# A change to a kernel

A Trainium2 kernel in Tile for eight cores. Each change is traced through the code before it is run; then its result is given, and at the end why.

## The inputs

From the reference program:

~~~python
kernel_name = 'mk_conv_preact_d2_conv_nhwc768_c8d5a5'
~~~

The reference program's inputs, by name, type and shape, before any split over the cores:

~~~text
x: bfloat16 [4, 32, 32, 768]
L0_conv_Wq: bfloat16 [768, 768]
L0_conv_bq: bfloat16 [768]
L0_conv_Wk: bfloat16 [768, 768]
L0_conv_bk: bfloat16 [768]
L0_conv_Wv: bfloat16 [768, 768]
L0_conv_bv: bfloat16 [768]
L0_conv_Wp: bfloat16 [768, 768]
L0_conv_bp: bfloat16 [768]
L0_conv_rel_h: bfloat16 [63, 64]
L0_conv_rel_w: bfloat16 [63, 64]
L1_conv_qkv_w: bfloat16 [2304, 768]
L1_conv_out_w: bfloat16 [768, 768]
~~~

## The kernel

This version passes the check below.

~~~python
from contextlib import ExitStack
import numpy as np
import ml_dtypes
import concourse.tile as tile
from concourse import bass, mybir
from concourse.libnrt import PhysicalAddress, get_dma_mask_from_physical, logical_to_physical_core_id
BF = mybir.dt.bfloat16
F32 = mybir.dt.float32
ALU = mybir.AluOpType
ACTF = mybir.ActivationFunctionType
ENG = mybir.EngineType
C = 768
NC = 6
HD = 64
OWN, HALO = 512, 96
MY = OWN + HALO
T = 1024
BIG = -30000.0
BIGD = 2.0 ** 60
def input_shard_spec():
    return {}
def _slot_rows(h):
    if h == 0:
        return list(range(32))
    return list(range(16, 32)) + [13, 14, 15] + list(range(0, 13))
def _tables():
    sel_h = np.zeros((2, 63, 1024), np.float32)
    for h in range(2):
        rho = _slot_rows(h)
        for s in range(32):
            for j in range(32):
                sel_h[h, rho[s] - rho[j] + 31, s * 32 + j] = 1
    sel_w = np.zeros((63, 1024), np.float32)
    for s in range(32):
        for j in range(32):
            sel_w[s - j + 31, s * 32 + j] = 1
    onehot = np.zeros((64, 1024), np.float32)
    for s in range(32):
        for w in range(32):
            onehot[s, s * 32 + w] = 1
            onehot[32 + w, s * 32 + w] = 1
    mask = np.zeros((2, 64, 512), np.float32)
    for h in range(2):
        rho = _slot_rows(h)
        for s in range(16):
            ci = min(max(rho[s], 3), 28)
            for w in range(32):
                cj = min(max(w, 3), 28)
                for j in range(32):
                    if abs(rho[j] - ci) > 3:
                        mask[h, j, s * 32 + w] = BIG
                    if abs(j - cj) > 3:
                        mask[h, 32 + j, s * 32 + w] = BIG
    ind = np.zeros((768, 32), np.float32)
    ind[np.arange(768), np.arange(768) // 24] = 1
    return sel_h, sel_w, onehot, mask, ind
def kernel(tc, ins, outs):
    nc = tc.nc
    out = outs[0].rearrange("b h w c -> (b h w) c")
    xf = ins["x"].rearrange("b h w c -> (b h w) c")
    bf = lambda a: np.ascontiguousarray(a).astype(ml_dtypes.bfloat16)
    sel_h, sel_w, onehot, mask, ind = _tables()
    selh_d = nc.inline_tensor(bf(sel_h), "c_selh")
    selw_d = nc.inline_tensor(bf(sel_w), "c_selw")
    oh_d = nc.inline_tensor(bf(onehot), "c_oh")
    mask_d = nc.inline_tensor(bf(mask), "c_mask")
    ident_d = nc.inline_tensor(bf(np.eye(128)), "c_ident")
    half = ind[0:384, 0:16]
    avg_d = nc.inline_tensor(bf((half @ half.T).reshape(3, 128, 384).transpose(1, 0, 2)), "c_avg")
    ones_np = np.ones((128, 2, 64), np.float32)
    ones_np[96:, 1] = 0
    ones_d = nc.inline_tensor(bf(ones_np), "c_ones")
    gather = [nc.dram_tensor(f"gather_buf{i}", [8, n, C], BF) for i, n in enumerate((128, 128, 128, 64, 64))]
    pid = nc.partition_id(engines=[ENG.SP, ENG.Activation])
    h = pid % 2
    G = [list(range(8))]
    with ExitStack() as es:
        con = es.enter_context(tc.sbuf_pool(name="con", bufs=1))
        ident = con.tile([128, 128], BF, name="ident")
        ones = con.tile([128, 2, 64], BF, name="ones")
        avg = con.tile([128, 3, 384], BF, name="avg")
        bq_b = con.tile([128, 3], BF, name="bq_b")
        bk_b = con.tile([128, 3], BF, name="bk_b")
        bp_b = con.tile([128, 6], BF, name="bp_b")
        bvl = con.tile([128, 6], BF, name="bvl")
        bias_f = con.tile([128, 12], F32, name="bias_f")
        eps = con.tile([128, 1], F32, name="eps")
        flg = con.tile([128, 36], F32, name="flg")
        tiny = con.tile([128, 1], F32, name="tiny")
        zt = con.tile([128, 288], BF, name="zt")
        xT = con.tile([128, NC, T], BF, name="xT")
        wp = con.tile([128, NC, C], BF, name="wp")
        OT = con.tile([128, 3, T], BF, name="OT")
        OTr = [con.tile([128, OWN], BF, name=f"OTr{p}") for p in range(3)]
        OTh = [con.tile([128, HALO], BF, name=f"OTh{p}") for p in range(3)]
        wtall = con.tile([128, 8, 6, 384], BF, name="wtall")
        st_mine = [con.tile([128, 3, 2], F32, name=f"st_mine{i}") for i in range(2)]
        st_peer = [con.tile([128, 3, 2], F32, name=f"st_peer{i}") for i in range(2)]
        cc = es.enter_context(tc.collective(
            replica_groups=G, sems=15,
            shared_outs=[t[:] for t in OTr + OTh] + [wtall[:], st_peer[0][:], st_peer[1][:]] + [g[:, :, :] for g in gather]))
        S_W, S_O, S_ST, S_G, S_H = 0, 1, 4, 6, 11
        def arm_info(arm, to):
            r = arm.logical % 8
            tp = logical_to_physical_core_id(arm.logical - r + to, arm.node_id_4)
            pa = PhysicalAddress.from_phys(tp)
            mask_ = get_dma_mask_from_physical(int(arm) % 128, tp)
            return dict(pid=pa.pnc, routing_id=pa.rid, dma_engine_mask=mask_), bin(mask_).count("1")
        ei = 0
        def evac(out_, in_, bias=None, scale=None, eng=None):
            nonlocal ei
            if eng is None:
                eng = "va"[ei % 2] if not (bias is not None and scale is not None) else "v"
                ei += 1
            if eng == "v":
                if bias is None and scale is None:
                    nc.vector.tensor_copy(out_, in_)
                elif scale is None:
                    nc.vector.tensor_scalar(out_, in_, bias, None, ALU.add)
                elif bias is None:
                    nc.vector.tensor_scalar(out_, in_, scale, None, ALU.mult)
                else:
                    nc.vector.tensor_scalar(out_, in_, bias, scale, ALU.add, ALU.mult)
            else:
                if bias is None:
                    if scale is None:
                        nc.scalar.copy(out_, in_)
                    else:
                        nc.scalar.mul(out_, in_, scale)
                else:
                    nc.scalar.activation(out_, in_, ACTF.Identity, bias=bias)
        def mm64(o, lhsT, rhs, start, stop, **kw):
            m = o.shape[0]
            for a in range(0, m, 64):
                b = min(a + 64, m)
                nc.tensor.matmul(o[a:b], lhsT=lhsT[:, a:b], rhs=rhs, start=start, stop=stop, **kw)
        def bank():
            return psm.tile([128, 512], F32, name="pa", tag="a")
        def bank2():
            return psm.tile([128, 2, 512], F32, name="pss", tag="s")
        def bank_o():
            return psm.tile([128, 512], F32, name="po", tag="o")
        keep = es.enter_context(ExitStack())
        sb0 = keep.enter_context(tc.sbuf_pool(name="sb0", bufs=1))
        QA = sb0.tile([128, 6, T], BF, name="QA")
        KA = sb0.tile([128, 6, T], BF, name="KA")
        VA = sb0.tile([128, 8, 384], BF, name="VA")
        sbp = keep.enter_context(tc.sbuf_pool(name="sbp", bufs=4))
        tr = keep.enter_context(ExitStack())
        sbx = tr.enter_context(tc.sbuf_pool(name="sbx", bufs=1))
        xn = sbx.tile([128, NC, T], BF, name="xn")
        wq = sbx.tile([128, NC, 384], BF, name="wq")
        wk = sbx.tile([128, NC, 384], BF, name="wk")
        wv = sbx.tile([128, NC, 384], BF, name="wv")
        wnat = sbx.tile([128, 3, C], BF, name="wnat")
        wts = sbx.tile([128, 6, 384], BF, name="wts")
        Rh = sbx.tile([128, 32, 32], BF, name="Rh")
        Rw = sbx.tile([128, 32, 32], BF, name="Rw")
        selh = sbx.tile([63, 1024], BF, name="selh")
        selw = sbx.tile([63, 1024], BF, name="selw")
        relh = sbx.tile([63, 2, 64], BF, name="relh")
        relw = sbx.tile([63, 2, 64], BF, name="relw")
        xnat = [sbx.tile([128, C], BF, name=f"xnat{t}") for t in range(8)]
        nc.gpsimd.memset(zt[:], 0.0)
        with tc.manual_schedule(engines={ENG.SP, ENG.Activation, ENG.Pool}):
            nc.scalar.dma_start(out=ident[:], in_=ident_d[:, :])
            nc.gpsimd.dma_start(out=ones[:], in_=ones_d[:, :, :])
            for arm in tc.SwitchCoreId([ENG.SP, ENG.Activation], n=128):
                r = arm.logical % 8
                rows = [r // 2 * 32 + q for q in _slot_rows(r % 2)]
                for t in range(8):
                    eng = nc.sync if t % 2 else nc.scalar
                    rt = rows[4 * t:4 * t + 4]
                    k0 = 0
                    while k0 < 4:
                        k1 = k0 + 1
                        while k1 < 4 and rt[k1] == rt[k1 - 1] + 1:
                            k1 += 1
                        eng.dma_start(out=xnat[t][32 * k0:32 * k1, :], in_=xf[32 * rt[k0]:32 * (rt[k0] + k1 - k0), :])
                        k0 = k1
            nc.scalar.preload_act_table_set("natural_log_exp_and_others")
            for i in range(2):
                nc.gpsimd.dma_start(out=relw[:, i, :], in_=ins["L0_conv_rel_w"][:, :])
                nc.gpsimd.dma_start(out=relh[:, i, :], in_=ins["L0_conv_rel_h"][:, :])
            nc.gpsimd.dma_start(out=selw[:], in_=selw_d[:, :])
            nc.gpsimd.dma_start(out=avg[:], in_=avg_d[:, :, :])
            nc.sync.dma_start(out=selh[:], in_=selh_d[bass.ds(h, 1), :, :].rearrange("o p f -> (o p) f"))
            wsl = lambda n: ins[n][:, bass.ds(h * 384, 384)].rearrange("(c p) f -> p c f", p=128)
            nc.sync.dma_start(out=wq[:], in_=wsl("L0_conv_Wq"))
            for arm in tc.SwitchCoreId([ENG.SP], n=128):
                r = arm.logical % 8
                if r < 6:
                    srcw = ins["L1_conv_qkv_w"][r * 384:(r + 1) * 384, :]
                else:
                    srcw = ins["L1_conv_out_w"][(r - 6) * 384:(r - 5) * 384, :]
                nc.sync.dma_start(out=wnat[:], in_=srcw.rearrange("(b p) d -> p b d", p=128))
            nc.sync.dma_start(out=wk[:], in_=wsl("L0_conv_Wk"))
            nc.sync.dma_start(out=wv[:], in_=wsl("L0_conv_Wv"))
            for par in range(2):
                o = KA[:].rearrange("p (a b) t -> p a b t", b=2)[64 * (1 - par):64 * (1 - par) + 64, :, par, :]
                for a in range(3):
                    nc.sync.dma_start(out=o[:, a, :], in_=oh_d[:, :])
            wpr = ins["L0_conv_Wp"]
            nc.sync.dma_start(out=wp[:, 0:3, :], in_=wpr[bass.ds(h * 384, 384), :].rearrange("(c p) f -> p c f", p=128))
            nc.sync.dma_start(out=wp[:, 3:6, :], in_=wpr[bass.ds(384 - h * 384, 384), :].rearrange("(c p) f -> p c f", p=128))
            with nc.allow_non_contiguous_dma("small bias loads"):
                vec = lambda n, o, l: ins[n][bass.ds(o, l)].rearrange("(c p) -> p c", p=128)
                nc.scalar.dma_start(out=bq_b[:], in_=vec("L0_conv_bq", h * 384, 384))
                nc.scalar.dma_start(out=bk_b[:], in_=vec("L0_conv_bk", h * 384, 384))
                nc.sync.dma_start(out=bvl[:, 0:3], in_=vec("L0_conv_bv", h * 384, 384))
                nc.sync.dma_start(out=bvl[:, 3:6], in_=vec("L0_conv_bv", 384 - h * 384, 384))
                nc.gpsimd.dma_start(out=bp_b[:], in_=ins["L0_conv_bp"].rearrange("(c p) -> p c", p=128))
        nc.gpsimd.memset(eps[:], 1e-5)
        nc.gpsimd.memset(flg[:], 0.0)
        nc.gpsimd.memset(tiny[:], 1.0 / BIGD)
        class Norm:
            def __init__(self, name, n, c0):
                self.n, self.c0 = n, c0
                self.hl = con.tile([128, 2, n, 2], BF, name=f"hl{name}")
                self.g = con.tile([128, n, 2], F32, name=f"g{name}")
                self.t = con.tile([128, n], F32, name=f"t{name}")
                self.r = con.tile([128, n], F32, name=f"r{name}")
                self.nb = con.tile([128, n], F32, name=f"nb{name}")
            def sums(self, ps, src):
                hl = self.hl
                nc.vector.tensor_copy(hl[:, 0], src)
                nc.vector.tensor_sub(hl[:, 1], src, hl[:, 0])
                for co in range(self.n):
                    near = [(k, ci) for k in range(2) for ci in range(self.n) if ci // 3 == co // 3 and abs(ci - co) < 2]
                    for k, ci in near:
                        mm64(ps[:, co, :], avg[:, ci % 3, co % 3 * 128:(co % 3 + 1) * 128], hl[:, k, ci, :], (k, ci) == near[0], (k, ci) == near[-1], skip_group_check=True)
            def rstd(self):
                g, t, r = self.g, self.t, self.r
                nc.vector.tensor_mul(t[:], g[:, :, 0], g[:, :, 0])
                nc.vector.tensor_sub(t[:], g[:, :, 1], t[:])
                nc.scalar.activation(t[:], t[:], ACTF.Ln, bias=eps[:])
                nc.scalar.activation(r[:], t[:], ACTF.Exp, scale=-0.5)
                nc.vector.scalar_tensor_tensor(self.nb[:], g[:, :, 0], -1.0, r[:], ALU.mult, ALU.mult)
            def scale(self, c):
                k = c - self.c0
                return self.r[:, k:k + 1], self.nb[:, k:k + 1]
        n0 = Norm("n0", 6, 0)
        ms = es.enter_context(ExitStack())
        ps0 = ms.enter_context(tc.psum_pool(name="ps0", bufs=1))
        sb_sq = ms.enter_context(tc.sbuf_pool(name="sbsq", bufs=8))
        ms.enter_context(tc.manual_schedule(engines={ENG.PE, ENG.DVE, ENG.Activation}))
        xps = [[ps0.tile([128, 2, 512], BF, name=f"xps{hf}{j}") for j in range(3)] for hf in range(2)]
        csum = ps0.tile([128, 6, 2], F32, name="csum")
        nc.tensor.matmul(csum[:].rearrange("p c k -> p (c k)"), lhsT=zt[:, 0:128], rhs=zt[:, 0:12], start=True, stop=False, skip_group_check=True)
        xsq = [sb_sq.tile([128, C], BF, name="xsq") for _ in range(8)]
        def x_sums(t):
            for c in range(NC):
                cs = slice(c * 128, c * 128 + 128)
                nc.tensor.matmul(csum[:, c, 0:1], lhsT=xnat[t][:, cs], rhs=ones[:, 0, 0:1], start=False, stop=t == 7, skip_group_check=True)
                nc.tensor.matmul(csum[:, c, 1:2], lhsT=xsq[t][:, cs], rhs=ones[:, 0, 0:1], start=False, stop=t == 7, skip_group_check=True)
        for t in range(8):
            nc.vector.tensor_mul(xsq[t][:], xnat[t][:], xnat[t][:])
        for hf in range(2):
            for t in range(4 * hf, 4 * hf + 4):
                for c in range(NC):
                    nc.tensor.transpose(xps[hf][c // 2][:, c % 2, (t % 4) * 128:(t % 4 + 1) * 128], xnat[t][:, c * 128:(c + 1) * 128], ident[:])
                if t:
                    x_sums(t - 1)
            for j in range(3):
                nc.scalar.copy(xT[:, 2 * j:2 * j + 2, hf * 512:hf * 512 + 512], xps[hf][j][:])
        x_sums(7)
        gps = ps0.tile([128, 6, 2], F32, name="gps")
        n0.sums(gps, csum[:])
        nc.vector.tensor_scalar(n0.g[:], gps[:], 1.0 / (24 * T), None, ALU.mult)
        n0.rstd()
        for c in range(NC):
            sc, sh = n0.scale(c)
            if c in (1, 4):
                nc.scalar.activation(xn[:, c, :], xT[:, c, :], ACTF.Identity, bias=sh, scale=sc)
            else:
                nc.vector.tensor_scalar(xn[:, c, :], xT[:, c, :], sc, sh, ALU.mult, ALU.add)
        nc.vector.tensor_copy(bias_f[:, 0:3], bq_b[:])
        nc.vector.tensor_copy(bias_f[:, 3:6], bk_b[:])
        ms.close()
        psx = es.enter_context(ExitStack())
        psm = psx.enter_context(tc.psum_pool(name="psm", bufs=2, reuse_waits="tile"))
        def gather_weights():
            for c in range(NC):
                ps = psm.tile([128, 384], BF, name="pswt", tag="o")
                for b in range(3):
                    nc.tensor.transpose(ps[:, b * 128:(b + 1) * 128], wnat[:, b, c * 128:(c + 1) * 128], ident[:])
                evac(wts[:, c, :], ps[:])
            return cc.remote_dma_broadcast_einops(
                wtall[:].rearrange("p r c f -> p r (c f)"), wts[:].rearrange("p c f -> p (c f)"),
                remote_sem=cc.sems[S_W], repeat="R p f -> S p R f")
        late = [None]
        def qk_half(w, p, i, dst, bias0, scale, ps=None):
            if ps is None:
                ps = bank()[:]
            for c in range(NC):
                mm64(ps, w[:, c, p * 128:(p + 1) * 128], xn[:, c, i * 512:(i + 1) * 512], c == 0, c == NC - 1)
            for par in range(2):
                pr = slice(64 * par, 64 * par + 64)
                evac(dst[pr, 2 * p + par, i * 512:(i + 1) * 512], ps[pr, :], bias_f[pr, bias0 + p:bias0 + p + 1], scale, late[0])
        def v_tile(t):
            ps = bank()
            for c in range(NC):
                mm64(ps[:, 0:384], xn[:, c, t * 128:(t + 1) * 128], wv[:, c, :], c == 0, c == NC - 1)
            evac(VA[:, t, :], ps[:, 0:384])
        def rel_bias(p, i, ps=None):
            if ps is None:
                ps = bank()[:]
            pq = ps.rearrange("p (s w) -> p s w", w=32)
            for k in range(32):
                for par in range(2):
                    src = slice(64 * par, 64 * par + 64)
                    d0 = 64 * (1 - par)
                    q = QA[:, 2 * p + par, i * 512:(i + 1) * 512].rearrange("p (s w) -> p s w", w=32)
                    nc.tensor.matmul(pq[d0 + 32:d0 + 64, :, k], lhsT=Rw[src, k, :], rhs=q[src, :, k], start=True, stop=True, skip_group_check=True)
                    if k % 2 == 0:
                        s = k // 2
                        nc.tensor.matmul(pq[d0:d0 + 32, s, :], lhsT=Rh[src, 16 * i + s, :], rhs=q[src, s, :], start=True, stop=True, skip_group_check=True)
            for par in range(2):
                d = slice(64 * (1 - par), 64 * (1 - par) + 64)
                evac(QA[d, 2 * p + par, i * 512:(i + 1) * 512], ps[d, :], eng=late[0])
        t2 = bank2()
        qk_half(wq, 0, 1, QA, 0, None, t2[:, 0, :])
        qk_half(wk, 0, 0, KA, 3, 0.125)
        for sel, rel, R in ((selw, relw, Rw), (selh, relh, Rh)):
            for i in range(2):
                ps = bank_o()
                mm64(ps[:], rel[:].rearrange("t i c -> t (i c)"), sel[:, i * 512:(i + 1) * 512], True, True)
                evac(R[:].rearrange("p s j -> p (s j)")[:, i * 512:(i + 1) * 512], ps[:])
        rel_bias(0, 1, bank_o()[:])
        qk_half(wk, 0, 1, KA, 3, 0.125)
        inc_w = gather_weights()
        def inverse(pd, dst, fcol):
            nc.vector.tensor_scalar(dst, pd, BIGD, None, ALU.min, ALU.max, accum_out=flg[:, 2 * fcol:2 * fcol + 1])
            nc.scalar.activation(dst, dst, ACTF.Ln, bias=tiny[:])
            nc.scalar.activation(dst, dst, ACTF.Exp, scale=-1.0, accum_out=flg[:, 2 * fcol + 1:2 * fcol + 2])
        def bias_p():
            bps = psm.tile([128, 6], F32, name="psbp", tag="a")
            for m in range(NC):
                for c in range(NC):
                    nc.tensor.matmul(bps[:, m:m + 1], lhsT=wp[:, c, m * 128:(m + 1) * 128], rhs=bvl[:, c:c + 1], start=c == 0, stop=c == NC - 1)
            nc.vector.tensor_add(bias_f[:, 6:12], bps[:], bp_b[:])
        L1 = {}
        def open_l1():
            tr.close()
            sb1 = keep.enter_context(tc.sbuf_pool(name="sb1", bufs=1, reuse_waits="tile"))
            QA1 = L1["QA1"] = sb1.tile([128, 12, OWN], BF, name="QA1")
            KA1 = L1["KA1"] = sb1.tile([128, 12, 640], BF, name="KA1")
            VA1 = L1["VA1"] = sb1.tile([128, 5, 768], BF, name="VA1")
            L1["x1"] = sb1.tile([128, NC, MY], BF, name="x1")
            L1["x1n"] = sb1.tile([128, NC, 640], BF, name="x1n")
            nc.gpsimd.memset(L1["x1n"][:, :, MY:640], 0.0)
            nc.gpsimd.memset(KA1[:, :, MY:640], 0.0)
            for par in range(2):
                pr = slice(64 * (1 - par), 64 * (1 - par) + 64)
                for a in range(6):
                    nc.sync.dma_start(out=QA1[pr, 2 * a + par, :], in_=mask_d[bass.ds(h, 1), :, :].rearrange("o p f -> (o p) f"))
                    nc.sync.dma_start(out=KA1[pr, 2 * a + par, 0:MY], in_=oh_d[:, 0:MY])
        q_, k_, b_ = lambda p, i: qk_half(wq, p, i, QA, 0, None), lambda p, i: qk_half(wk, p, i, KA, 3, 0.125), rel_bias
        fill = {0: lambda: (v_tile(0), v_tile(1)), 1: lambda: v_tile(2), 2: lambda: (q_(0, 0), v_tile(3)), 3: lambda: v_tile(4),
                4: lambda: (b_(0, 0), v_tile(5)), 5: lambda: v_tile(6), 6: lambda: v_tile(7),
                8: lambda: q_(1, 1), 10: lambda: k_(1, 0), 12: lambda: b_(1, 1), 13: lambda: k_(1, 1), 18: lambda: q_(1, 0), 20: lambda: b_(1, 0),
                22: lambda: q_(2, 1), 24: lambda: k_(2, 0), 27: lambda: k_(2, 1), 29: lambda: b_(2, 1), 33: lambda: q_(2, 0), 36: lambda: b_(2, 0),
                38: open_l1, 39: bias_p}
        units = [(p, i, kt) for p in range(3) for i in (1, 0) for kt in range(8)]
        state = {}
        def l0_scores(u):
            p, i, kt = units[u]
            ps = bank2()
            for par in range(2):
                hd = 2 * p + par
                mm64(ps[:, par, :], KA[:, hd, kt * 128:(kt + 1) * 128], QA[:, hd, i * 512:(i + 1) * 512], True, True)
            pt = sbp.tile([128, 2, 512], BF, name="pt")
            nc.scalar.activation(pt[:], ps[:], ACTF.Exp)
            state[u] = pt
        def l0_av(u):
            p, i, kt = units[u]
            pt = state.pop(u)
            if kt == 0:
                state["po"] = bank_o()
                state["acc"] = sbp.tile([128, 2, 512], BF, name="acc", bufs=2)
                state["p0"] = pt
            po, acc = state["po"], state["acc"]
            for par in range(2):
                hd = 2 * p + par
                nc.tensor.matmul(po[64 * par:64 * par + 64, :], lhsT=VA[:, kt, hd * 64:hd * 64 + 64], rhs=pt[:, par, :], start=kt == 0, stop=kt == 7, skip_group_check=True)
            if kt == 1:
                nc.vector.tensor_add(acc[:], state["p0"][:], pt[:])
            elif kt > 1:
                nc.vector.tensor_add(acc[:], acc[:], pt[:])
            if kt == 7:
                return lambda: l0_norm(p, i, po, acc)
        def l0_norm(p, i, po, acc):
            pd = bank()
            for par in range(2):
                nc.tensor.matmul(pd[64 * par:64 * par + 64, :], lhsT=ones[:, 0, :], rhs=acc[:, par, :], start=True, stop=True)
            rec = sbp.tile([128, 512], F32, name="rec", bufs=2)
            inverse(pd[:], rec[:], 2 * p + i)
            nc.vector.tensor_mul(OT[:, p, i * 512:(i + 1) * 512], po[:], rec[:])
            for arm in tc.SwitchCoreId([ENG.Pool], n=128):
                r = arm.logical % 8
                to, n = arm_info(arm, r ^ 1)
                if i:
                    sends = [(512, 512, 0)] if r % 2 == 0 else [(608, 416, 0), (512, 96, 416)]
                else:
                    sends = [(416, 96, 0)] if r % 2 == 0 else [(0, 96, 0)]
                dst, sem = (OTr[p], cc.sems[S_O + p]) if i else (OTh[p], cc.sems[S_H + p])
                for a, ln, d in sends:
                    cc.remote_dma(dst[:, d:d + ln], OT[:, p, a:a + ln], remote_sem=sem, **to)
                cc.wait_inc(sem, n * (2 if i and r % 2 == 0 else 1), acquire=[dst[:]])
        pend = {}
        nu = len(units)
        for u in range(nu):
            l0_scores(u)
            if u >= 2:
                nx = l0_av(u - 2)
                if nx:
                    pend[u + 1] = nx
            if u in pend:
                pend.pop(u)()
            late[0] = "v" if u >= 16 else None
            if u in fill:
                fill[u]()
        x1, x1n, QA1, KA1, VA1 = (L1[k] for k in ("x1", "x1n", "QA1", "KA1", "VA1"))
        cc.wait_inc(cc.sems[S_W], inc_w, acquire=[wtall[:]])
        pa, ph = [None] * 6, [None] * 6
        early = (0, 3, 1, 4, 5)
        def main_only(ms):
            for m in ms:
                mm64(pa[m], ident[:], xT[:, m, 0:OWN], True, False, skip_group_check=True)
                for c in early:
                    src = OT[:, c, 0:OWN] if c < 3 else OTr[c - 3][:, 0:OWN]
                    mm64(pa[m], wp[:, c, m * 128:(m + 1) * 128], src, False, False, skip_group_check=True)
        def halo_only(ms, bank_):
            mm64(bank_, zt[:, 0:128], zt[:], True, False, skip_group_check=True)
            for m in ms:
                mm64(ph[m], ident[:], xT[:, m, OWN:MY], False, False, skip_group_check=True)
                for c in (0, 3, 1, 4):
                    src = OT[:, c, OWN:MY] if c < 3 else OTh[c - 3][:]
                    mm64(ph[m], wp[:, c, m * 128:(m + 1) * 128], src, False, False, skip_group_check=True)
        ms = es.enter_context(ExitStack())
        ms.enter_context(tc.manual_schedule(engines={ENG.PE, ENG.DVE, ENG.Activation}))
        l0_av(nu - 2)
        t2 = bank2()
        pa[0], pa[1] = t2[:, 0, :], t2[:, 1, :]
        main_only([0])
        nx = l0_av(nu - 1)
        main_only([1])
        nx()
        t2 = bank2()
        pa[2], pa[3] = t2[:, 0, :], t2[:, 1, :]
        main_only([2, 3])
        n1 = [Norm(f"n1{hf}", 3, 3 * hf) for hf in range(2)]
        bn1 = con.tile([128, 6, 6], F32, name="bn1")
        mv1 = con.tile([128, 6, 2], F32, name="mv1")
        sq1 = con.tile([128, 6], F32, name="sq1")
        def exchange(hf):
            for arm in tc.SwitchCoreId([ENG.Pool], n=128):
                r = arm.logical % 8
                to, n = arm_info(arm, r ^ 1)
                cc.remote_dma(st_peer[hf][:], st_mine[hf][:], remote_sem=cc.sems[S_ST + hf], **to)
                cc.wait_inc(cc.sems[S_ST + hf], n, acquire=[st_peer[hf][:]])
        def x1_evac(m):
            nc.scalar.activation(x1[:, m, 0:OWN], pa[m], ACTF.Identity, bias=bias_f[:, 6 + m:7 + m])
        def main_last(m):
            mm64(pa[m], wp[:, 2, m * 128:(m + 1) * 128], OT[:, 2, 0:OWN], False, True, skip_group_check=True)
        for m in range(4):
            main_last(m)
        for m in (4, 5):
            pa[m] = bank()[:]
            main_only([m])
            main_last(m)
        def halos():
            for k in range(2):
                t1 = bank_o()[:, 0:3 * HALO].rearrange("p (m t) -> p m t", m=3)
                for m in range(3):
                    ph[3 * k + m] = t1[:, m, :]
                halo_only(range(3 * k, 3 * k + 3), t1.rearrange("p m t -> p (m t)"))
            for m in range(6):
                for c, src in ((2, OT[:, 2, OWN:MY]), (5, OTh[2][:])):
                    mm64(ph[m], wp[:, c, m * 128:(m + 1) * 128], src, False, c == 5, skip_group_check=True)
        for hf in range(2):
            ms_ = range(3 * hf, 3 * hf + 3)
            cs = slice(3 * hf, 3 * hf + 3)
            for m in ms_:
                nc.vector.bn_stats(bn1[:, m, :], pa[m])
            for m in ms_:
                nc.vector.bn_aggr(mv1[:, m, :], bn1[:, m, :])
            nc.vector.tensor_add(mv1[:, cs, 0], mv1[:, cs, 0], bias_f[:, 6 + 3 * hf:9 + 3 * hf])
            nc.vector.tensor_mul(sq1[:, cs], mv1[:, cs, 0], mv1[:, cs, 0])
            nc.vector.tensor_add(mv1[:, cs, 1], mv1[:, cs, 1], sq1[:, cs])
            for m in ((0, 1), (2, 3))[hf]:
                x1_evac(m)
            gps = psm.tile([128, 3, 2], F32, name="gps", tag="s")
            n1[hf].sums(gps, mv1[:, cs, :])
            nc.vector.tensor_scalar(st_mine[hf][:], gps[:], 0.5 / 24, None, ALU.mult)
            exchange(hf)
            if hf == 0:
                halos()
        for m in (4, 5):
            x1_evac(m)
        for m in range(6):
            nc.scalar.activation(x1[:, m, OWN:MY], ph[m], ACTF.Identity, bias=bias_f[:, 6 + m:7 + m])
        def x1_norm(hf):
            nc.vector.tensor_add(n1[hf].g[:], st_mine[hf][:], st_peer[hf][:])
            n1[hf].rstd()
            for c in range(3 * hf, 3 * hf + 3):
                sc, sh = n1[hf].scale(c)
                nc.vector.tensor_scalar(x1n[:, c, 0:MY], x1[:, c, :], sc, sh, ALU.mult, ALU.add)
        x1_norm(0)
        sbq = keep.enter_context(tc.sbuf_pool(name="sbq", bufs=4))
        def wblk(b, c):
            return wtall[:, b // 3, c, (b % 3) * 128:(b % 3) * 128 + 128]
        def qk_job(base, dst, scale, ps_, a, n):
            def run(ps, cs):
                for k, p in enumerate(ps_):
                    for c in cs:
                        mm64(ps[:, k * n:(k + 1) * n], wblk(base + p, c), x1n[:, c, a:a + n], c == 0, c == NC - 1, skip_group_check=True)
            def ev(ps, eng=None):
                for par in range(2):
                    pr = slice(64 * par, 64 * par + 64)
                    d = dst[:].rearrange("p (a b) t -> p a b t", b=2)[pr, ps_[0]:ps_[-1] + 1, par, a:a + n]
                    evac(d, ps[pr, 0:len(ps_) * n].rearrange("p (a t) -> p a t", a=len(ps_)), scale=scale, eng=eng)
            return run, ev
        def v_job(t, hf):
            def run(ps, cs):
                for c in cs:
                    mm64(ps[:, 0:384], x1n[:, c, t * 128:t * 128 + 128], wtall[:, 4 + hf, c, :], c == 0, c == NC - 1)
            def ev(ps, eng=None):
                evac(VA1[:, t, hf * 384:hf * 384 + 384], ps[:, 0:384], eng=eng)
            return run, ev
        first_jobs = [v_job(t, hf) for t in (0, 1, 4) for hf in range(2)]
        psx.close()
        psb = psx.enter_context(tc.psum_pool(name="psb", bufs=8, reuse_waits="tile"))
        def bank8():
            return psb.tile([128, 512], F32, name="pb")
        first = [bank8()[:] for _ in range(6)]
        for ps, (run, ev) in zip(first, first_jobs):
            run(ps, range(0, 3))
        x1_norm(1)
        for ps, (run, ev) in zip(first, first_jobs):
            run(ps, range(3, 6))
            ev(ps)
        ms.close()
        for k in range(3):
            run, ev = qk_job(6, KA1, 0.125, (2 * k, 2 * k + 1), 0, 256)
            ps = bank8()[:]
            run(ps, range(6))
            ev(ps)
        for k in range(2):
            for run, ev in (qk_job(6, KA1, 0.125, (3 * k, 3 * k + 1, 3 * k + 2), 512, 128), qk_job(0, QA1, None, (3 * k, 3 * k + 1, 3 * k + 2), 0, 128)):
                ps = bank8()[:]
                run(ps, range(6))
                ev(ps)
        halves = ((0, 1, 2), (3, 4, 5))
        def q_jobs(t):
            return [qk_job(0, QA1, None, ps_, t * 128, 128) for ps_ in halves]
        def kv_jobs(t):
            return [qk_job(6, KA1, 0.125, ps_, t * 128, 128) for ps_ in halves] + [v_job(t, hf) for hf in range(2)]
        psx.close()
        psm = psx.enter_context(tc.psum_pool(name="psm1", bufs=2, reuse_waits="tile"))
        O1 = sbq.tile([128, NC, OWN], BF, name="O1", bufs=1)
        def blocks_of(t):
            if t == 0:
                return [(0, 0, 128), (1, 0, 128), (4, 0, 96)]
            if t == 3:
                return [(3, 0, 128), (2, 0, 128), (4, 32, 96)]
            return [(t, 0, 128), (t + 1, 32, 96), (t - 1, 0, 96)]
        def l1_scores(u):
            t, p = u // 6, u % 6
            ps = bank2()
            o = 0
            for kb, q0, nq in blocks_of(t):
                for par in range(2):
                    hd = 2 * p + par
                    mm64(ps[:, par, o:o + nq], KA1[:, hd, kb * 128:kb * 128 + 128], QA1[:, hd, t * 128 + q0:t * 128 + q0 + nq], True, True)
                o += nq
            pt = sbq.tile([128, 2, 352], BF, name="pt1")
            nc.scalar.activation(pt[:, :, 0:o], ps[:, :, 0:o], ACTF.Exp)
            state[u] = pt
        def l1_av(u):
            t, p = u // 6, u % 6
            pt = state.pop(u)
            if p % 2 == 0:
                state["po"] = bank_o()
            po, pd = state["po"][:].rearrange("p (k a q) -> k p a q", k=2, a=2)[0], state["po"][:].rearrange("p (k a q) -> k p a q", k=2, a=2)[1]
            bl = blocks_of(t)
            for dst, w in ((po, lambda kb, hd: VA1[:, kb, hd * 64:hd * 64 + 64]), (pd, lambda kb, hd: ones[:, kb // 4, :])):
                o = 0
                for bi, (kb, q0, nq) in enumerate(bl):
                    for par in range(2):
                        nc.tensor.matmul(dst[64 * par:64 * par + 64, p % 2, q0:q0 + nq], lhsT=w(kb, 2 * p + par), rhs=pt[:, par, o:o + nq], start=bi == 0, stop=bi == len(bl) - 1, skip_group_check=True)
                    o += nq
            if p % 2 == 1:
                rec = sbp.tile([128, 512], F32, name="rec", bufs=2)
                inverse(state["po"][:, 256:512], rec[:, 0:256], 6 + 3 * t + p // 2)
                nc.vector.tensor_mul(O1[:, p - 1:p + 1, t * 128:(t + 1) * 128], po, rec[:, 0:256].rearrange("p (a q) -> p a q", a=2))
        def send_out(ot, n, row, i):
            sem, buf = cc.sems[S_G + i], gather[i]
            for arm in tc.SwitchCoreId([ENG.Pool, ENG.SP, ENG.Activation], n=128):
                r = arm.logical % 8
                if r:
                    to, _ = arm_info(arm, 0)
                    cc.remote_dma(buf[r, :, :], ot, remote_sem=sem, **to)
                else:
                    base = arm.logical
                    me = int(arm) % 128
                    cnt = sum(bin(get_dma_mask_from_physical(logical_to_physical_core_id(base + q, arm.node_id_4), me)).count("1") for q in range(1, 8))
                    nc.scalar.dma_start(out=out[row:row + n, :], in_=ot)
                    cc.wait_inc(sem, cnt, acquire=[buf[:, :, :]])
                    v = out.rearrange("(r a) c -> r (a c)", r=8)[1:8, row * C:(row + n) * C]
                    nc.sync.dma_start(out=v.rearrange("r (s x) -> s r x", s=16), in_=buf[1:8, :, :].rearrange("r a c -> r (a c)").rearrange("r (s x) -> s r x", s=16))
        def l1_out(t):
            ot = sbq.tile([128, C], BF, name="ot", bufs=3)
            pss = [bank(), bank()]
            for cs in (range(0, 3), range(3, 6)):
                for hf in range(2):
                    ps = pss[hf]
                    for c in cs:
                        mm64(ps[:, 0:384], O1[:, c, t * 128:(t + 1) * 128], wtall[:, 6 + hf, c, :], c == 0, c == 5, skip_group_check=True)
                    if cs[0] == 0:
                        for k in range(3):
                            mm64(ps[:, k * 128:(k + 1) * 128], x1[:, 3 * hf + k, t * 128:(t + 1) * 128], ident[:], False, False, skip_group_check=True)
            for hf in range(2):
                evac(ot[:, hf * 384:(hf + 1) * 384], pss[hf][:, 0:384], eng="va"[hf])
            send_out(ot[:], 128, t * 128, t)
        def l1_out_last(t):
            pss = [bank(), bank()]
            for cs in (range(0, 3), range(3, 6)):
                for k in range(2):
                    ps = pss[k]
                    tok = slice(t * 128 + 64 * k, t * 128 + 64 * k + 64)
                    for c in cs:
                        for hf in range(2):
                            nc.tensor.matmul(ps[64 * hf:64 * hf + 64, 0:384], lhsT=O1[:, c, tok], rhs=wtall[:, 6 + hf, c, :], start=c == 0, stop=c == 5, skip_group_check=True)
                    if cs[0] == 0:
                        for j in range(3):
                            for hf in range(2):
                                nc.tensor.matmul(ps[64 * hf:64 * hf + 64, j * 128:(j + 1) * 128], lhsT=x1[:, 3 * hf + j, tok], rhs=ident[:], start=False, stop=False, skip_group_check=True)
            for k in range(2):
                ot = sbq.tile([64, C], BF, name="otl", bufs=2)
                for hf in range(2):
                    evac(ot[:, hf * 384:(hf + 1) * 384], pss[k][64 * hf:64 * hf + 64, 0:384], eng="va"[hf])
                send_out(ot[:], 64, t * 128 + 64 * k, t + k)
        todo = {0: kv_jobs(2) + q_jobs(1), 1: kv_jobs(3) + q_jobs(2), 2: q_jobs(3)}
        for u in range(24):
            l1_scores(u)
            if u >= 2:
                l1_av(u - 2)
            t = u // 6
            if todo.get(t):
                run, ev = todo[t].pop(0)
                ps = bank()[:]
                run(ps, range(6))
                ev(ps, "v")
            if u % 6 == 2 and u > 6:
                l1_out(t - 1)
        l1_av(22)
        l1_av(23)
        l1_out_last(3)
~~~

## The check

Each version is built for the chip and then run in the instruction-level simulator with its race detector on. The run must end, and the outputs must be finite and agree with the reference within bounds. A version can fail by a data race, a semaphore race, a deadlock, NaN or inf, wrong values, a read of memory that it has not written, or a refusal by the build. The simulator fills memory that was never written with NaN and refuses most reads of bytes that still belong to an earlier tile. Tile gives a tile its slot at its first write; tiles of one tag take their slots in the order in which the code first writes them, while other ready work may be reordered; a deadlock over slots is found when the kernel is built.

## Change 1, to the kernel above

~~~diff
--- before.py
+++ after.py
@@ -214,32 +214,33 @@
         nc.gpsimd.memset(flg[:], 0.0)
         nc.gpsimd.memset(tiny[:], 1.0 / BIGD)
         class Norm:
-            def __init__(self, name, n, c0):
-                self.n, self.c0 = n, c0
-                self.hl = con.tile([128, 2, n, 2], BF, name=f"hl{name}")
+            def __init__(self, name, n, c0, num):
+                self.n, self.c0, self.num = n, c0, float(num)
+                self.hl = con.tile([128, n, 2, 2], BF, name=f"hl{name}")
                 self.g = con.tile([128, n, 2], F32, name=f"g{name}")
                 self.t = con.tile([128, n], F32, name=f"t{name}")
                 self.r = con.tile([128, n], F32, name=f"r{name}")
                 self.nb = con.tile([128, n], F32, name=f"nb{name}")
-            def sums(self, ps, src):
+            def sums(self, ps, src, dst):
                 hl = self.hl
-                nc.vector.tensor_copy(hl[:, 0], src)
-                nc.vector.tensor_sub(hl[:, 1], src, hl[:, 0])
+                nc.vector.tensor_copy(hl[:, :, :, 0], src)
+                nc.vector.tensor_sub(hl[:, :, :, 1], src, hl[:, :, :, 0])
                 for co in range(self.n):
-                    near = [(k, ci) for k in range(2) for ci in range(self.n) if ci // 3 == co // 3 and abs(ci - co) < 2]
-                    for k, ci in near:
-                        mm64(ps[:, co, :], avg[:, ci % 3, co % 3 * 128:(co % 3 + 1) * 128], hl[:, k, ci, :], (k, ci) == near[0], (k, ci) == near[-1], skip_group_check=True)
+                    near = [ci for ci in range(self.n) if ci // 3 == co // 3 and abs(ci - co) < 2]
+                    for ci in near:
+                        mm64(ps[:, co].rearrange("p a b -> p (a b)"), avg[:, ci % 3, co % 3 * 128:(co % 3 + 1) * 128], hl[:, ci].rearrange("p a b -> p (a b)"), ci == near[0], ci == near[-1], skip_group_check=True)
+                nc.vector.tensor_reduce(dst, ps[:], mybir.AxisListType.X, ALU.add)
             def rstd(self):
-                g, t, r = self.g, self.t, self.r
+                g, t, r, num = self.g, self.t, self.r, self.num
                 nc.vector.tensor_mul(t[:], g[:, :, 0], g[:, :, 0])
-                nc.vector.tensor_sub(t[:], g[:, :, 1], t[:])
-                nc.scalar.activation(t[:], t[:], ACTF.Ln, bias=eps[:])
+                nc.vector.scalar_tensor_tensor(t[:], g[:, :, 1], num, t[:], ALU.mult, ALU.subtract)
+                nc.scalar.activation(t[:], t[:], ACTF.Ln, bias=eps[:], scale=num ** -2)
                 nc.scalar.activation(r[:], t[:], ACTF.Exp, scale=-0.5)
-                nc.vector.scalar_tensor_tensor(self.nb[:], g[:, :, 0], -1.0, r[:], ALU.mult, ALU.mult)
+                nc.vector.scalar_tensor_tensor(self.nb[:], g[:, :, 0], -1.0 / num, r[:], ALU.mult, ALU.mult)
             def scale(self, c):
                 k = c - self.c0
                 return self.r[:, k:k + 1], self.nb[:, k:k + 1]
-        n0 = Norm("n0", 6, 0)
+        n0 = Norm("n0", 6, 0, 24 * T)
         ms = es.enter_context(ExitStack())
         ps0 = ms.enter_context(tc.psum_pool(name="ps0", bufs=1))
         sb_sq = ms.enter_context(tc.sbuf_pool(name="sbsq", bufs=8))
@@ -255,18 +256,24 @@
                 nc.tensor.matmul(csum[:, c, 1:2], lhsT=xsq[t][:, cs], rhs=ones[:, 0, 0:1], start=False, stop=t == 7, skip_group_check=True)
         for t in range(8):
             nc.vector.tensor_mul(xsq[t][:], xnat[t][:], xnat[t][:])
-        for hf in range(2):
-            for t in range(4 * hf, 4 * hf + 4):
-                for c in range(NC):
-                    nc.tensor.transpose(xps[hf][c // 2][:, c % 2, (t % 4) * 128:(t % 4 + 1) * 128], xnat[t][:, c * 128:(c + 1) * 128], ident[:])
-                if t:
-                    x_sums(t - 1)
-            for j in range(3):
-                nc.scalar.copy(xT[:, 2 * j:2 * j + 2, hf * 512:hf * 512 + 512], xps[hf][j][:])
-        x_sums(7)
-        gps = ps0.tile([128, 6, 2], F32, name="gps")
-        n0.sums(gps, csum[:])
-        nc.vector.tensor_scalar(n0.g[:], gps[:], 1.0 / (24 * T), None, ALU.mult)
+        def x_transposes(t):
+            hf = t // 4
+            for c in range(NC):
+                nc.tensor.transpose(xps[hf][c // 2][:, c % 2, (t % 4) * 128:(t % 4 + 1) * 128], xnat[t][:, c * 128:(c + 1) * 128], ident[:])
+            if t % 4 == 3:
+                for j in range(3):
+                    nc.scalar.copy(xT[:, 2 * j:2 * j + 2, hf * 512:hf * 512 + 512], xps[hf][j][:])
+        for t in range(4):
+            x_transposes(t)
+            x_sums(t)
+        for t in range(4, 8):
+            x_sums(t)
+        gps = ps0.tile([128, 6, 2, 2], F32, name="gps")
+        for t in range(4, 6):
+            x_transposes(t)
+        n0.sums(gps, csum[:], n0.g[:])
+        for t in range(6, 8):
+            x_transposes(t)
         n0.rstd()
         for c in range(NC):
             sc, sh = n0.scale(c)
@@ -329,8 +336,9 @@
         rel_bias(0, 1, bank_o()[:])
         qk_half(wk, 0, 1, KA, 3, 0.125)
         inc_w = gather_weights()
-        def inverse(pd, dst, fcol):
+        def inverse_a(pd, dst, fcol):
             nc.vector.tensor_scalar(dst, pd, BIGD, None, ALU.min, ALU.max, accum_out=flg[:, 2 * fcol:2 * fcol + 1])
+        def inverse_b(dst, fcol):
             nc.scalar.activation(dst, dst, ACTF.Ln, bias=tiny[:])
             nc.scalar.activation(dst, dst, ACTF.Exp, scale=-1.0, accum_out=flg[:, 2 * fcol + 1:2 * fcol + 2])
         def bias_p():
@@ -388,13 +396,17 @@
             elif kt > 1:
                 nc.vector.tensor_add(acc[:], acc[:], pt[:])
             if kt == 7:
-                return lambda: l0_norm(p, i, po, acc)
+                return lambda: l0_norm(p, i, po, acc), lambda: l0_norm2(p, i, po)
         def l0_norm(p, i, po, acc):
             pd = bank()
             for par in range(2):
                 nc.tensor.matmul(pd[64 * par:64 * par + 64, :], lhsT=ones[:, 0, :], rhs=acc[:, par, :], start=True, stop=True)
             rec = sbp.tile([128, 512], F32, name="rec", bufs=2)
-            inverse(pd[:], rec[:], 2 * p + i)
+            inverse_a(pd[:], rec[:], 2 * p + i)
+            state["rec"] = rec
+        def l0_norm2(p, i, po):
+            rec = state.pop("rec")
+            inverse_b(rec[:], 2 * p + i)
             nc.vector.tensor_mul(OT[:, p, i * 512:(i + 1) * 512], po[:], rec[:])
             for arm in tc.SwitchCoreId([ENG.Pool], n=128):
                 r = arm.logical % 8
@@ -414,7 +426,7 @@
             if u >= 2:
                 nx = l0_av(u - 2)
                 if nx:
-                    pend[u + 1] = nx
+                    pend[u + 1], pend[u + 2] = nx
             if u in pend:
                 pend.pop(u)()
             late[0] = "v" if u >= 16 else None
@@ -423,7 +435,9 @@
         x1, x1n, QA1, KA1, VA1 = (L1[k] for k in ("x1", "x1n", "QA1", "KA1", "VA1"))
         cc.wait_inc(cc.sems[S_W], inc_w, acquire=[wtall[:]])
         pa, ph = [None] * 6, [None] * 6
-        early = (0, 3, 1, 4, 5)
+        early = (0, 3, 1, 4)
+        def main_5(m):
+            mm64(pa[m], wp[:, 5, m * 128:(m + 1) * 128], OTr[2][:], False, False, skip_group_check=True)
         def main_only(ms):
             for m in ms:
                 mm64(pa[m], ident[:], xT[:, m, 0:OWN], True, False, skip_group_check=True)
@@ -443,13 +457,16 @@
         t2 = bank2()
         pa[0], pa[1] = t2[:, 0, :], t2[:, 1, :]
         main_only([0])
-        nx = l0_av(nu - 1)
+        nx, nx2 = l0_av(nu - 1)
         main_only([1])
         nx()
+        nx2()
         t2 = bank2()
         pa[2], pa[3] = t2[:, 0, :], t2[:, 1, :]
         main_only([2, 3])
-        n1 = [Norm(f"n1{hf}", 3, 3 * hf) for hf in range(2)]
+        for m in range(4):
+            main_5(m)
+        n1 = [Norm(f"n1{hf}", 3, 3 * hf, 48) for hf in range(2)]
         bn1 = con.tile([128, 6, 6], F32, name="bn1")
         mv1 = con.tile([128, 6, 2], F32, name="mv1")
         sq1 = con.tile([128, 6], F32, name="sq1")
@@ -468,6 +485,7 @@
         for m in (4, 5):
             pa[m] = bank()[:]
             main_only([m])
+            main_5(m)
             main_last(m)
         def halos():
             for k in range(2):
@@ -490,9 +508,8 @@
             nc.vector.tensor_add(mv1[:, cs, 1], mv1[:, cs, 1], sq1[:, cs])
             for m in ((0, 1), (2, 3))[hf]:
                 x1_evac(m)
-            gps = psm.tile([128, 3, 2], F32, name="gps", tag="s")
-            n1[hf].sums(gps, mv1[:, cs, :])
-            nc.vector.tensor_scalar(st_mine[hf][:], gps[:], 0.5 / 24, None, ALU.mult)
+            gps = psm.tile([128, 3, 2, 2], F32, name="gps", tag="s")
+            n1[hf].sums(gps, mv1[:, cs, :], st_mine[hf][:])
             exchange(hf)
             if hf == 0:
                 halos()
@@ -541,16 +558,6 @@
             run(ps, range(3, 6))
             ev(ps)
         ms.close()
-        for k in range(3):
-            run, ev = qk_job(6, KA1, 0.125, (2 * k, 2 * k + 1), 0, 256)
-            ps = bank8()[:]
-            run(ps, range(6))
-            ev(ps)
-        for k in range(2):
-            for run, ev in (qk_job(6, KA1, 0.125, (3 * k, 3 * k + 1, 3 * k + 2), 512, 128), qk_job(0, QA1, None, (3 * k, 3 * k + 1, 3 * k + 2), 0, 128)):
-                ps = bank8()[:]
-                run(ps, range(6))
-                ev(ps)
         halves = ((0, 1, 2), (3, 4, 5))
         def q_jobs(t):
             return [qk_job(0, QA1, None, ps_, t * 128, 128) for ps_ in halves]
@@ -592,8 +599,11 @@
                     o += nq
             if p % 2 == 1:
                 rec = sbp.tile([128, 512], F32, name="rec", bufs=2)
-                inverse(state["po"][:, 256:512], rec[:, 0:256], 6 + 3 * t + p // 2)
-                nc.vector.tensor_mul(O1[:, p - 1:p + 1, t * 128:(t + 1) * 128], po, rec[:, 0:256].rearrange("p (a q) -> p a q", a=2))
+                inverse_a(state["po"][:, 256:512], rec[:, 0:256], 6 + 3 * t + p // 2)
+                def finish():
+                    inverse_b(rec[:, 0:256], 6 + 3 * t + p // 2)
+                    nc.vector.tensor_mul(O1[:, p - 1:p + 1, t * 128:(t + 1) * 128], po, rec[:, 0:256].rearrange("p (a q) -> p a q", a=2))
+                return finish
         def send_out(ot, n, row, i):
             sem, buf = cc.sems[S_G + i], gather[i]
             for arm in tc.SwitchCoreId([ENG.Pool, ENG.SP, ENG.Activation], n=128):
@@ -641,19 +651,31 @@
                 for hf in range(2):
                     evac(ot[:, hf * 384:(hf + 1) * 384], pss[k][64 * hf:64 * hf + 64, 0:384], eng="va"[hf])
                 send_out(ot[:], 64, t * 128 + 64 * k, t + k)
-        todo = {0: kv_jobs(2) + q_jobs(1), 1: kv_jobs(3) + q_jobs(2), 2: q_jobs(3)}
+        kq = lambda k: qk_job(6, KA1, 0.125, (2 * k, 2 * k + 1), 0, 256)
+        kh = lambda k: qk_job(6, KA1, 0.125, halves[k], 512, 128)
+        q0 = q_jobs(0)
+        kv2, kv3, q1, q2, q3 = kv_jobs(2), kv_jobs(3), q_jobs(1), q_jobs(2), q_jobs(3)
+        def do(jobs, eng=None):
+            for run, ev in jobs:
+                ps = bank()[:]
+                run(ps, range(6))
+                ev(ps, eng)
+        do([kq(0), kh(0), q0[0]])
+        todo = {0: [kq(1)], 1: [kh(1), q0[1]], 2: [kq(2)], 3: kv2[0:2], 4: kv2[2:4], 5: q1,
+                6: kv3[0:1], 7: kv3[1:2], 8: kv3[2:3], 9: kv3[3:4], 10: q2[0:1], 11: q2[1:2], 13: q3[0:1], 16: q3[1:2]}
+        fin = {}
         for u in range(24):
             l1_scores(u)
+            if u in fin:
+                fin.pop(u)()
             if u >= 2:
-                l1_av(u - 2)
-            t = u // 6
-            if todo.get(t):
-                run, ev = todo[t].pop(0)
-                ps = bank()[:]
-                run(ps, range(6))
-                ev(ps, "v")
-            if u % 6 == 2 and u > 6:
-                l1_out(t - 1)
-        l1_av(22)
-        l1_av(23)
+                f = l1_av(u - 2)
+                if f:
+                    fin[u + 1] = f
+            do(todo.get(u, []), None if u < 6 else "v")
+            if u % 6 == 3 and u > 6:
+                l1_out(u // 6 - 1)
+        f = l1_av(22)
+        f = l1_av(23)
+        f()
         l1_out_last(3)
~~~

### Trace

**Step 1. The hunks in order.**
- `Norm`: `hl` becomes [128, n, 2, 2] with hi/lo innermost, `sums` takes `dst` and ends in `tensor_reduce`, and `rstd` works on raw sums with `num`.
- Prologue: transposes and `x_sums` are reordered, and PSUM `gps` is [128, 6, 2, 2].
- `inverse` is split into `inverse_a` (VectorE) and `inverse_b` (ScalarE).
- `l0_av` returns two closures, `pend` gets two entries, and `state["rec"]` is new.
- `early` loses chunk 5, which moves to `main_5`.
- `n1` gets `num=48`, and its `gps` (tag "s") grows to four values per chunk.
- The `bank8` K/Q jobs of the `psb` pool are removed.
- `l1_av` returns `finish`.
- The tail has a new `todo`, a `fin` dictionary, moved `l1_out` calls, and new closing calls.

**Step 2. Norm shapes and algebra.** `hl[:, :, :, 0]` is [128, n, 2], as are `csum[:]` and `mv1[:, cs, :]`. `ps[:, co]` flattens to 4 columns and `hl[:, ci]` to 4 columns, so the matmul shapes agree. Reducing X over [128, n, 2, 2] gives [128, n, 2], which fits `n0.g` and `st_mine`. Only one tensor input comes from PSUM in the copy, the subtract and the reduce.

For n0, num = 24576: t = num·g1 − g0², and the scale `num ** -2` makes it the variance. The shift is −g0/num·r. For n1 the two cores' 24-channel sums of means give 48. The scaling matches the removed `1.0 / (24 * T)` and `0.5 / 24`.

**Step 3. Prologue order.** Do the banks still fit? Six `xps` tiles are 2 KiB each, with `csum` and `gps` one bank each, so 8 banks. `csum` is opened by the `zt` matmul, every later one has `start=False`, and t=7 is last. `gps` groups run one `co` at a time, so a `first_mm` clear does not cut into an open group.

On TensorE, transposes 4 and 5 precede the sums, and 6 and 7 follow. On ScalarE the half-1 copies wait for transpose 7, which waits for nothing on ScalarE after it. No cycle appears, and `xn` reads `xT` after both halves are copied.

**Step 4. L0 closures.** kt == 7 falls on units 7, 15, 23, 31, 39 and 47. At u=9 `l0_av(7)` sets `pend[10]` and `pend[11]`. At u=10 `l0_norm` writes `state["rec"]`, and at u=11 `l0_norm2` pops it. The middle trip at u=25 sets 26 and 27, and the last in the loop at u=41 sets 42 and 43, both below 48. Unit 47 is handled by `nx()` and `nx2()`.

Tag "o" has two slots: the old `po` is held to u=11, the next is taken at u=10, and the third only at u=18. The slots suffice.

**Step 5. `main_5`.** Is `OTr[2]` on time? Its send is in the second closure at u=43, before the manual block. Each `pa[m]` is opened by the identity matmul in `main_only`, then takes chunk 5 with flags false, and `main_last` closes it. For m = 4 and 5 the order is `main_only`, `main_5`, `main_last`. All six chunks are added once. `gps` under tag "s" still follows `x1_evac` of the two tiles that free the slot.

**Step 6. Moved K/Q jobs.** Is each operand written before `l1_scores` reads it?
- Before u=0: kq(0) covers p 0–1 of blocks 0 and 1; kh(0) covers p 0–2 of block 4; q0[0] covers p 0–2.
- u=2 needs kq(1), done at u=0. u=3 needs kh(1) and q0[1], done at u=1. u=4 needs kq(2), done at u=2.
- t=1 starts at u=6: K block 2 at u=3, V block 2 at u=4, q1 at u=5.
- t=2 starts at u=12: K block 3 at u=6 and 7, V at u=8 and 9, q2 at u=10 and 11.
- t=3 starts at u=18: q3 at u=13 and 16.

The widest job uses 2 × 256 = 512 fp32 columns, one bank. All of it lands in time.

**Step 7. `finish` bookkeeping.** `rec`, `t`, `p` and `po` are locals of each `l1_av` call, so a later `state["po"]` does not disturb the closure. `l1_av(v)` with v odd runs at u = v + 2 and stores `fin[u + 1] = f`, that is `fin[v + 3]`.
- First: v=1 at u=3, stored in `fin[4]`, popped at u=4.
- Middle: v=11 at u=13, stored in `fin[14]`, popped at u=14; `l1_out(1)` comes at u=15.
- v=17: `fin[20]`, popped at u=20; `l1_out(2)` comes at u=21.
- v=19: at u=21, `fin[22]`, popped at u=22.
- v=21: at u=23, `fin[24]`.

Who pops `fin[24]`? The only pop is `if u in fin: fin.pop(u)()` inside `for u in range(24)`, whose last u is 23. After the loop stand `f = l1_av(22)`, `f = l1_av(23)` and `f()`. Unit 22 has p = 4, so it returns None; unit 23 returns its own closure, and that is the one called. Nothing calls the closure of unit 21.

**Step 8. What that closure would have written.** Unit 21 has t = 3, p = 3. Its `finish` is the sole writer of `O1[:, p - 1:p + 1, t * 128:(t + 1) * 128]`, which is chunks 2 and 3, columns 384 to 511. `O1` is a fresh tile with bufs=1 and no memset. The other t=3 writes are chunks 0–1 (unit 19) and 4–5 (unit 23).

`l1_out_last(3)` loops c over 0–2 and then 3–5 with `lhsT=O1[:, c, tok]`, and `tok` covers 384–447 and 448–511. So c = 2 and c = 3 read bytes which this tile never received. They are either untouched NaN fill or leftovers of tiles from the closed `sbx` pool, depending on the address of `sbq`. The read is unconditional on every core.

**Step 9. Remaining places.** In the tail, `l1_out` holds both "a" slots; the preceding jobs evacuate without needing it, so no slot cycle shows. The largest `flg` column is 2·17 + 1 = 35, inside 36. `l1_out(0)` at u=9 follows `fin[8]`.

**Step 10. Weighing.** The one fault found is certain on every schedule: the deferred `finish` of unit 21 is stored under key 24 and dropped, so the last output projection reads an unwritten quarter-token slice of `O1`. The direct fault is the read of unwritten or stale bytes. Forecast: failure as a read of memory never written, with NaN as the nearest alternative label.

Verdict before the run: it reads memory that it has not written, or goes out of bounds (chance of passing: 3 in 100).

### Result

The version read memory that it had not written, or went out of bounds.

~~~text
concourse.bass_interp.WorkerFailure: Worker process crashed during simulation: 1 (exit code 1), 2 (exit code 1), 3 (exit code 1), 4 (exit code 1), 5 (exit code 1), 6 (exit code 1), 7 (exit code 1), 8 (exit code 1)
Worker 1 raised RuntimeError: Attempt to read data for sbuf tensor O1_5813 (id: 146) accessed memory that's potentially conflicting with
- xnat5_159 (line 163, id: 52)
(The other workers' errors are in this exception's `raised`, and on stderr.)
~~~

## Trying a fix

Steps 7 and 8 found this fault. The refused `O1_5813` read is `l1_out_last(3)` reading chunks 2 and 3, which the dropped `fin[24]` closure should have written; `xnat5_159`, line 163, is the earlier `sbx` tile whose bytes remain there. The closure must run before the projection.

~~~diff
--- before.py
+++ after.py
@@ -676,4 +676,5 @@
             if u % 6 == 3 and u > 6:
                 l1_out(u // 6 - 1)
+        fin.pop(24)()
         f = l1_av(22)
         f = l1_av(23)
~~~

`fin` holds exactly key 24 after the loop, so the pop succeeds and all six chunks of the last token block are written. Calling it before `l1_av(22)` keeps the loop's order and finishes the old `po` before the next bank and `rec` are taken. No new tile appears. The residual risk is a value or slot fault elsewhere in the large change that the early stop concealed; the recount of jobs and PSUM banks shows none. Chance of passing: 91 in 100.

The patched version passed the check.

The pass confirms that the missing call was the only fault the check reports; the patched version was not run on a chip. The patch cures it and gives up nothing: the deferral stays. Calling the closure at the end of trip 23 would also do. The try says that the bytes of `xnat5_159` "remain there"; worker 1's message says only "potentially conflicting". The pass tests the change's other hunks together, none of them alone.

## Why change 1 failed

The rule that decides is the checker's: most reads of bytes that still belong to an earlier tile are refused, this read of `O1` among them. The message names only the tiles; that the read lies in chunk 2 or 3 follows from the run of the patch, whose one effect on `O1` is the write of those two chunks.

In the passing kernel `inverse` and `tensor_mul` ran inside `l1_av` itself, so each call for odd `p` left its part of `O1` written. A chip would be harmed too (not run): by the code, stale SBUF contents would enter the last 128 token rows of each core.

The trace in hindsight. Step 7 decided it by carrying `fin[v + 3]` to the last stored entry, and step 8 by following that to the data; both hold. The result leans to the second half of step 8's "untouched NaN fill or leftovers": worker 1 met bytes that may still be an earlier tile's. Step 9's "no slot cycle shows" was only a brief look; the failing run got past the build, and the patched version passed, which bears it out.

To carry over. When work is deferred to a later loop trip through a dictionary keyed by trip number, compute the key of the last stored entry and check that the loop or the code after it pops that key before the data is read.
